# Two-layer fused cross-attention over 16 token chunks, pipelined as 32 units, with hand-written semaphores, float32r hi/lo splits and shared staging buffers

A Trainium2 kernel in raw Bass, reviewed for correctness before it was run.

## The reference

~~~python
import numpy as np
import jax
import jax.numpy as jnp
def _softmax(x, axis=-1):
    return jax.nn.softmax(x, axis=axis)
def _gelu(x):
    return jax.nn.gelu(x, approximate=True)
def _silu(x):
    return jax.nn.silu(x)
def _sigmoid(x):
    return jax.nn.sigmoid(x)
def _layernorm(x, axis=-1, eps=1e-05):
    m = jnp.mean(x, axis=axis, keepdims=True)
    v = jnp.var(x, axis=axis, keepdims=True)
    return (x - m) / jnp.sqrt(v + eps)
def _scatter_add(tgt, idx, src, axis=0):
    return tgt.at[idx].add(src)
def _segment_sum(src, seg, n):
    return jax.ops.segment_sum(src, seg, n)
kernel_name = 'mk_xattn_seq_d2_seqx_r4_90ccdf'
def setup_inputs(seed: int=0):
    np.random.seed(seed)
    _w = jnp.asarray
    def _rec_inputs():
        import jax
        import jax.numpy as jnp
        _rk = jax.random.key(seed)
        x = -0.0001233 + 1 * jax.random.normal(jax.random.fold_in(_rk, 1), (32, 256, 320), jnp.float32)
        _lenS = 256 - jax.random.randint(jax.random.fold_in(_rk, 7), (32,), 0, max(1, 256 // 4) + 1, jnp.int32)
        _lenS2 = 77 - jax.random.randint(jax.random.fold_in(_rk, 8), (32,), 0, max(1, 77 // 4) + 1, jnp.int32)
        _ctx_2048P = jax.random.normal(jax.random.fold_in(_rk, 11), (32, 16, 512), jnp.float32)
        _ctx_2048c = jax.random.dirichlet(jax.random.fold_in(_rk, 511), 0.3 * jnp.ones((16,), jnp.float32), (32, 77))
        _ctx_2048t = jnp.einsum('bsk,bkd->bsd', _ctx_2048c, _ctx_2048P)
        _ctx_2048t = _ctx_2048t * jax.lax.rsqrt(jnp.mean(jnp.square(_ctx_2048t)) + 1e-12) * 0.953939
        ctx_2048 = 0.00266749 + 0.998873 * (_ctx_2048t + 0.3 * jax.random.normal(jax.random.fold_in(_rk, 611), (32, 77, 512), jnp.float32))
        return (x, ctx_2048)
    x, ctx_2048 = _rec_inputs()
    def _L0_xattn_setup():
        import jax, jax.numpy as jnp
        import numpy as np
        B, S, C = (2, 1024, 320)
        CA = 512
        HEADS = 20
        HD = C // HEADS
        N_TXT, N_OBJ, N_OTH, N_IP = (77, 4, 4, 16)
        SCALE_OBJ = SCALE_OTH = SCALE_IP = 1.0
        RESCALE = 1.0
        def _heads(x):
            b, l, _ = x.shape
            return x.reshape(b, l, HEADS, HD).transpose(0, 2, 1, 3)
        def _merge(x):
            b, h, l, d = x.shape
            return x.transpose(0, 2, 1, 3).reshape(b, l, h * d)
        def _sdpa(q, k, v):
            scale = 1.0 / np.sqrt(HD).astype(np.float32)
            s = jnp.einsum('bhqd,bhkd->bhqk', q, k) * scale
            p = jax.nn.softmax(s, axis=-1)
            return jnp.einsum('bhqk,bhkd->bhqd', p, v)
        key = jax.random.key(seed)
        ks = jax.random.split(key, 16)
        g = lambda k, shp, fan: jax.random.normal(k, shp, jnp.float32) / np.sqrt(fan).astype(np.float32)
        return {'hidden_states': jax.random.normal(ks[0], (B, S, C), jnp.float32), 'encoder_hidden_states': jax.random.normal(ks[1], (B, N_TXT + N_OBJ + N_OTH + N_IP, CA), jnp.float32), 'to_q_w': g(ks[2], (C, C), C), 'to_k_w': g(ks[3], (CA, C), CA), 'to_v_w': g(ks[4], (CA, C), CA), 'to_k_object_w': g(ks[5], (CA, C), CA), 'to_v_object_w': g(ks[6], (CA, C), CA), 'to_k_others_w': g(ks[7], (CA, C), CA), 'to_v_others_w': g(ks[8], (CA, C), CA), 'to_k_ip_w': g(ks[9], (CA, C), CA), 'to_v_ip_w': g(ks[10], (CA, C), CA), 'to_out_w': g(ks[11], (C, C), C), 'to_out_b': jnp.zeros((C,), jnp.float32)}
    _L0_xattn_all = _L0_xattn_setup()
    _L0_xattn_in = {k: v for k, v in _L0_xattn_all.items() if k in ('to_q_w', 'to_k_w', 'to_v_w', 'to_k_object_w', 'to_v_object_w', 'to_k_others_w', 'to_v_others_w', 'to_k_ip_w', 'to_v_ip_w', 'to_out_w', 'to_out_b')}
    del _L0_xattn_all
    def _L1_xattn_setup():
        import jax, jax.numpy as jnp
        import numpy as np
        NUM_HEADS = 20
        TEXT_LEN = 77
        IP_SCALE = 1.0
        def _attend(q, k, v, sm_scale):
            scores = jnp.einsum('bhsd,bhld->bhsl', q, k) * sm_scale
            probs = jax.nn.softmax(scores, axis=-1)
            return jnp.einsum('bhsl,bhld->bhsd', probs, v)
        def _split_heads(x, h):
            b, s, c = x.shape
            return x.reshape(b, s, h, c // h).transpose(0, 2, 1, 3)
        def _merge_heads(x):
            b, h, s, d = x.shape
            return x.transpose(0, 2, 1, 3).reshape(b, s, h * d)
        key = jax.random.key(seed)
        ks = jax.random.split(key, 8)
        B, S, C, CC, L = (8, 1024, 320, 512, TEXT_LEN + 4)
        sd_q = 1.0 / np.sqrt(C)
        sd_kv = 1.0 / np.sqrt(CC)
        return {'hidden_states': jax.random.normal(ks[0], (B, S, C), jnp.float32), 'encoder_hidden_states': jax.random.normal(ks[1], (B, L, CC), jnp.float32), 'Wq': jax.random.normal(ks[2], (C, C), jnp.float32) * sd_q, 'Wk': jax.random.normal(ks[3], (C, CC), jnp.float32) * sd_kv, 'Wv': jax.random.normal(ks[4], (C, CC), jnp.float32) * sd_kv, 'Wk_ip': jax.random.normal(ks[5], (C, CC), jnp.float32) * sd_kv, 'Wv_ip': jax.random.normal(ks[6], (C, CC), jnp.float32) * sd_kv, 'Wo': jax.random.normal(ks[7], (C, C), jnp.float32) * sd_q, 'bo': jnp.zeros((C,), jnp.float32)}
    _L1_xattn_all = _L1_xattn_setup()
    _L1_xattn_in = {k: v for k, v in _L1_xattn_all.items() if k in ('Wq', 'Wk', 'Wv', 'Wk_ip', 'Wv_ip', 'Wo', 'bo')}
    del _L1_xattn_all
    return {'x': x, 'ctx_2048': ctx_2048, 'L0_xattn_to_q_w': _L0_xattn_in['to_q_w'], 'L0_xattn_to_k_w': _L0_xattn_in['to_k_w'], 'L0_xattn_to_v_w': _L0_xattn_in['to_v_w'], 'L0_xattn_to_k_object_w': _L0_xattn_in['to_k_object_w'], 'L0_xattn_to_v_object_w': _L0_xattn_in['to_v_object_w'], 'L0_xattn_to_k_others_w': _L0_xattn_in['to_k_others_w'], 'L0_xattn_to_v_others_w': _L0_xattn_in['to_v_others_w'], 'L0_xattn_to_k_ip_w': _L0_xattn_in['to_k_ip_w'], 'L0_xattn_to_v_ip_w': _L0_xattn_in['to_v_ip_w'], 'L0_xattn_to_out_w': _L0_xattn_in['to_out_w'], 'L0_xattn_to_out_b': _L0_xattn_in['to_out_b'], 'L1_xattn_Wq': _L1_xattn_in['Wq'], 'L1_xattn_Wk': _L1_xattn_in['Wk'], 'L1_xattn_Wv': _L1_xattn_in['Wv'], 'L1_xattn_Wk_ip': _L1_xattn_in['Wk_ip'], 'L1_xattn_Wv_ip': _L1_xattn_in['Wv_ip'], 'L1_xattn_Wo': _L1_xattn_in['Wo'], 'L1_xattn_bo': _L1_xattn_in['bo']}
def reference(x, ctx_2048, L0_xattn_to_q_w, L0_xattn_to_k_w, L0_xattn_to_v_w, L0_xattn_to_k_object_w, L0_xattn_to_v_object_w, L0_xattn_to_k_others_w, L0_xattn_to_v_others_w, L0_xattn_to_k_ip_w, L0_xattn_to_v_ip_w, L0_xattn_to_out_w, L0_xattn_to_out_b, L1_xattn_Wq, L1_xattn_Wk, L1_xattn_Wv, L1_xattn_Wk_ip, L1_xattn_Wv_ip, L1_xattn_Wo, L1_xattn_bo):
    import jax
    import jax.numpy as jnp
    def _L0_xattn_ref(hidden_states, encoder_hidden_states, to_q_w, to_k_w, to_v_w, to_k_object_w, to_v_object_w, to_k_others_w, to_v_others_w, to_k_ip_w, to_v_ip_w, to_out_w, to_out_b):
        import jax, jax.numpy as jnp
        import numpy as np
        B, S, C = (2, 1024, 320)
        CA = 512
        HEADS = 20
        HD = C // HEADS
        N_TXT, N_OBJ, N_OTH, N_IP = (77, 4, 4, 16)
        SCALE_OBJ = SCALE_OTH = SCALE_IP = 1.0
        RESCALE = 1.0
        def _heads(x):
            b, l, _ = x.shape
            return x.reshape(b, l, HEADS, HD).transpose(0, 2, 1, 3)
        def _merge(x):
            b, h, l, d = x.shape
            return x.transpose(0, 2, 1, 3).reshape(b, l, h * d)
        def _sdpa(q, k, v):
            scale = 1.0 / np.sqrt(HD).astype(np.float32)
            s = jnp.einsum('bhqd,bhkd->bhqk', q, k) * scale
            p = jax.nn.softmax(s, axis=-1)
            return jnp.einsum('bhqk,bhkd->bhqd', p, v)
        residual = hidden_states
        end = N_TXT
        ehs_txt = encoder_hidden_states[:, :end]
        ehs_obj = encoder_hidden_states[:, end:end + N_OBJ]
        ehs_oth = encoder_hidden_states[:, end + N_OBJ:end + N_OBJ + N_OTH]
        ehs_ip = encoder_hidden_states[:, end + N_OBJ + N_OTH:]
        q = _heads(hidden_states @ to_q_w)
        h_txt = _sdpa(q, _heads(ehs_txt @ to_k_w), _heads(ehs_txt @ to_v_w))
        h_obj = _sdpa(q, _heads(ehs_obj @ to_k_object_w), _heads(ehs_obj @ to_v_object_w))
        h_oth = _sdpa(q, _heads(ehs_oth @ to_k_others_w), _heads(ehs_oth @ to_v_others_w))
        h_ip = _sdpa(q, _heads(ehs_ip @ to_k_ip_w), _heads(ehs_ip @ to_v_ip_w))
        out = _merge(h_txt) + SCALE_OBJ * _merge(h_obj) + SCALE_OTH * _merge(h_oth) + SCALE_IP * _merge(h_ip)
        out = out @ to_out_w + to_out_b
        out = (out + residual) / RESCALE
        return out
    def _L1_xattn_ref(hidden_states, encoder_hidden_states, Wq, Wk, Wv, Wk_ip, Wv_ip, Wo, bo):
        import jax, jax.numpy as jnp
        import numpy as np
        NUM_HEADS = 20
        TEXT_LEN = 77
        IP_SCALE = 1.0
        def _attend(q, k, v, sm_scale):
            scores = jnp.einsum('bhsd,bhld->bhsl', q, k) * sm_scale
            probs = jax.nn.softmax(scores, axis=-1)
            return jnp.einsum('bhsl,bhld->bhsd', probs, v)
        def _split_heads(x, h):
            b, s, c = x.shape
            return x.reshape(b, s, h, c // h).transpose(0, 2, 1, 3)
        def _merge_heads(x):
            b, h, s, d = x.shape
            return x.transpose(0, 2, 1, 3).reshape(b, s, h * d)
        residual = hidden_states
        B, S, C = hidden_states.shape
        H = NUM_HEADS
        D = C // H
        sm_scale = 1.0 / jnp.sqrt(jnp.asarray(D, hidden_states.dtype))
        text = encoder_hidden_states[:, :TEXT_LEN, :]
        ip = encoder_hidden_states[:, TEXT_LEN:, :]
        q = _split_heads(hidden_states @ Wq.T, H)
        k = _split_heads(text @ Wk.T, H)
        v = _split_heads(text @ Wv.T, H)
        out_text = _merge_heads(_attend(q, k, v, sm_scale))
        k_ip = _split_heads(ip @ Wk_ip.T, H)
        v_ip = _split_heads(ip @ Wv_ip.T, H)
        out_ip = _merge_heads(_attend(q, k_ip, v_ip, sm_scale))
        out = out_text + IP_SCALE * out_ip
        out = out @ Wo.T + bo
        return out + residual
    x = _L0_xattn_ref(x, ctx_2048, L0_xattn_to_q_w, L0_xattn_to_k_w, L0_xattn_to_v_w, L0_xattn_to_k_object_w, L0_xattn_to_v_object_w, L0_xattn_to_k_others_w, L0_xattn_to_v_others_w, L0_xattn_to_k_ip_w, L0_xattn_to_v_ip_w, L0_xattn_to_out_w, L0_xattn_to_out_b)
    x = _L1_xattn_ref(x, ctx_2048, L1_xattn_Wq, L1_xattn_Wk, L1_xattn_Wv, L1_xattn_Wk_ip, L1_xattn_Wv_ip, L1_xattn_Wo, L1_xattn_bo)
    return x
_drawn_inputs = setup_inputs
def setup_inputs(seed=0):
    import zlib
    import numpy as np
    out = dict(_drawn_inputs(seed))
    spreads = {'L0_xattn_to_out_b': (0.0, 0.1), 'L1_xattn_bo': (0.0, 0.1)}
    factors = {}
    for name, (base, spread) in spreads.items():
        noise = np.random.default_rng([zlib.crc32(name.encode()), seed]).standard_normal(out[name].shape)
        drawn = base * np.exp(spread * noise) if base else spread * noise
        out[name] = jnp.asarray(drawn.astype(out[name].dtype))
    for name, factor in factors.items():
        out[name] = (out[name] * factor).astype(out[name].dtype)
    return out
~~~

## The kernel

A first version; none has passed the check yet.

The kernel runs both cross-attention layers over 16 chunks of 512 tokens each, as 32 units in a software pipeline spread over all five engines. Projections and scores use float32r operands split into high and low parts, which for the scores are stacked along the contraction rows. The softmax maximum enters as two extra rows (96 and 97), so one matmul yields shifted scores. Keys of a head pair fill 128-row tiles, with the leftover 26 keys packed into three remainder tiles. Layer 0 goes to a DRAM buffer that layer 1 reloads chunk by chunk.

~~~python
from contextlib import ExitStack
import numpy as np
import concourse.bass as bass
from concourse import mybir
F32 = mybir.dt.float32
F32R = mybir.dt.float32r
ALU = mybir.AluOpType
ACT = mybir.ActivationFunctionType
AX = mybir.AxisListType
NB, SQ, C, L, CC = 32, 256, 320, 77, 512
H, D = 20, 16
G = H // 2
TOK = NB * SQ
N = 512
NCH = TOK // N
NU = 2 * NCH
LK = L * 2
KW = 160
CUT = 128 - L
TAIL = L - CUT
REM = [[0, 1, 2, 3], [4, 5, 6], [7, 8, 9]]
MT = [128, 128, 64]
PR = 6
XR = 4
SEGS = [(0, 3), (3, 6), (6, 8), (8, 10)]
def slot(g):
    return g if g < 7 else g + 1
def constants():
    ident = np.eye(128, dtype=np.float32)
    ind = np.zeros((128, 13, 32), np.float32)
    for g in range(G):
        t = slot(g) // 4
        ind[:L, g, 2 * t] = 1.0
        ind[L:, g, 2 * t + 1] = 1.0
    mask = np.zeros((128, 24), np.float32)
    mask[:L, 0] = 1.0
    mask[L:, 1] = 1.0
    for t, groups in enumerate(REM):
        for j, g in enumerate(groups):
            ind[32 * j:32 * j + TAIL, 10 + t, 8 + j] = 1.0
            mask[32 * j:32 * j + TAIL, 2 + 2 * g + 1] = 1.0
    for p in range(2):
        mask[(np.arange(128) // 16) % 2 == p, 22 + p] = 1.0
    neg = np.zeros((2, KW), np.float32)
    neg[0, :L] = -1.0
    neg[1, L:LK] = -1.0
    return ident, ind.reshape(128, 13 * 32), mask, neg
class Lane:
    def __init__(self, sem):
        self.sem, self.n, self.queue, self.seen = sem, 0, [], {}
    def wait(self, *events):
        for ev in events:
            if ev is not None and self.seen.get(id(ev[0]), 0) < ev[1]:
                self.seen[id(ev[0])] = ev[1]
                self.queue.append(lambda e, ev=ev: e.wait_ge(ev[0], ev[1]))
    def do(self, fn):
        self.queue.append(fn)
    def mark(self, fn):
        self.n += 1
        self.queue.append(lambda e: fn(e).then_inc(self.sem, 1))
        return self.sem, self.n
    def play(self, eng):
        for fn in self.queue:
            fn(eng)
class Channel:
    def __init__(self, sem):
        self.sem, self.n = sem, 0
    def start(self, lane, dst, src):
        self.n += 16
        lane.do(lambda e: e.dma_start(dst, src).then_inc(self.sem, 16))
        return self.sem, self.n
def build(nc, a):
    with ExitStack() as ctx:
        def sb(name, shape, dt=F32):
            return ctx.enter_context(nc.sbuf_tensor(name, shape, dt))
        def sem(name):
            return ctx.enter_context(nc.semaphore(name))
        Wq = sb("Wq", [128, 6, C], F32R)
        Wo = sb("Wo", [128, 6, C], F32R)
        Wk = sb("Wk", [128, 2, 4, C], F32R)
        Wv = sb("Wv", [128, 2, 4, C], F32R)
        X32 = sb("X32", [128, XR, 3, N])
        XS = sb("XS", [128, 5, N], F32R)
        OS = sb("OS", [128, 5, N], F32R)
        R32 = sb("R32", [128, 3, N])
        CS = sb("CS", [128, 2, 4, LK], F32R)
        KnH = sb("KnH", [128, 3, 2, KW], F32R)
        KnL = sb("KnL", [128, 3, 2, KW], F32R)
        Kst = sb("Kst", [98, 2, G, 2, KW], F32R)
        QnH = sb("QnH", [128, 3, N], F32R)
        QnL = sb("QnL", [128, 3, N], F32R)
        Qst = sb("Qst", [98, 2, G, N], F32R)
        VA = sb("VA", [128, 2, 2, C])
        VR = sb("VR", [128, 2, 2, C])
        P = sb("P", [128, PR, N])
        ZT = sb("ZT", [128, N])
        MTs = ZT[0:H, :].bitcast(F32R)
        Mx = sb("Mx", [128, 4, 2, G])
        RM = sb("RM", [128, 4, 12])
        Zs = sb("Zs", [128, 4, 12, 2])
        Rg = sb("Rg", [128, 4, H])
        Rx = sb("Rx", [128, 4, C])
        C32 = Rx[:, :, :].rearrange("p a b -> p (a b)")[:, 0:4 * LK].rearrange("p (k n) -> p k n", k=4)
        ident = sb("ident", [128, 128])
        ind = sb("ind", [128, 13, 32])
        mask = sb("mask", [128, 24])
        neg = sb("neg", [128, KW])
        bias = sb("bias", [128, 2, 3])
        def bank(name):
            return ctx.enter_context(nc.psum_tensor(name, [128, N], F32))
        pO = [bank(f"pO{m}") for m in range(3)]
        pZ = bank("pZ")
        pS = [bank(f"pS{i}") for i in range(2)]
        pR = [bank(f"pR{i}") for i in range(2)]
        pe, act, dve, pool, sp = (Lane(sem(n)) for n in ("s_pe", "s_act", "s_dve", "s_pool", "s_sp"))
        d_const = Channel(sem("d_const"))
        d_w = Channel(sem("d_w"))
        d_x = [Channel(sem(f"d_x{i}")) for i in range(XR)]
        d_c = Channel(sem("d_c"))
        d_k = [Channel(sem(f"d_k{i}")) for i in range(2)]
        d_q = [Channel(sem(f"d_q{i}")) for i in range(2)]
        d_m = [Channel(sem(f"d_m{i}")) for i in range(2)]
        d_v = [Channel(sem(f"d_v{i}")) for i in range(2)]
        d_y = [Channel(sem(f"d_y{i}")) for i in range(XR)]
        ev = {}
        def get(*key):
            return ev.get(key)
        free = [None, None]
        turn = [0]
        def ring():
            b = turn[0] % 2
            turn[0] += 1
            pe.wait(free[b])
            return b
        def parts(m):
            return MT[m]
        def load_const():
            for dst, src in ((ident[:, :], a["ident"]), (ind[:, :, :].rearrange("p a b -> p (a b)"), a["ind"]),
                             (mask[:, :], a["mask"]), (neg[96:98, :], a["neg"]),
                             (bias[:, :, :].rearrange("p a b -> p (a b)"), a["bias"])):
                ev["const"] = d_const.start(sp, dst, src)
            z = [pool.mark(lambda e, T=T: e.memset(T[:, :, :, LK:KW].bitcast(F32), 0.0)) for T in (KnH, KnL)]
            z.append(pool.mark(lambda e: e.memset(VR[:, :, :, :], 0.0)))
            dve.wait(get("const"))
            for i in range(2):
                src = neg[96:98, :].rearrange("p (o n) -> p o n", o=1).broadcast_to([2, 2 * G, KW])
                ev["Kst const"] = dve.mark(lambda e, i=i, src=src: e.tensor_copy(
                    Kst[96:98, i, :, :, :].rearrange("p g b n -> p (g b) n"), src))
            ev["pads"] = z[-1]
        def load_weight(name, l, dst, k, users):
            stage = R32[:, :, :].rearrange("p a b -> p (a b)")[:, 0:k * C].rearrange("p (k c) -> p k c", k=k)
            sp.wait(get("stage free"))
            ev["W", name, l, "raw"] = d_w.start(sp, stage, a[f"{name}{l}"].rearrange("(k p) c -> p k c", p=128))
            act.wait(get("W", name, l, "raw"), users)
            h = act.mark(lambda e: e.activation(dst[0], stage, ACT.Copy))
            dve.wait(h, users, get("W", name, l, "raw"))
            ev["W", name, l] = dve.mark(lambda e: e.tensor_tensor(dst[1], stage, dst[0].bitcast(F32), ALU.subtract))
            ev["stage free"] = ev["W", name, l]
        def load_weight_tail(name, l, W, users):
            stage = R32[:, :, :].rearrange("p a b -> p (a b)")[:, 0:3 * C].rearrange("p (k c) -> p k c", k=3)
            sp.wait(get("stage free"))
            ev["W", name, l, "raw"] = d_w.start(sp, stage, a[f"{name}{l}"].rearrange("(k p) c -> p k c", p=128))
            act.wait(get("W", name, l, "raw"), users)
            h = act.mark(lambda e: e.activation(W[:, 0:3, :], stage, ACT.Copy))
            dve.wait(h, users, get("W", name, l, "raw"))
            ev["W", name, l] = dve.mark(lambda e: e.tensor_tensor(
                W[:, 3:6, :], stage, W[:, 0:3, :].bitcast(F32), ALU.subtract))
            ev["stage free"] = ev["W", name, l]
        def load_kvq(l):
            last = 16 * l - 1
            load_weight("Wk", l, (Wk[:, 0], Wk[:, 1]), 4, get("V pe", last, 1))
            load_weight("Wv", l, (Wv[:, 0], Wv[:, 1]), 4, get("V pe", last, 1))
            load_weight_tail("Wq", l, Wq, get("Q pe", last, 2))
        def load_o(l):
            load_weight_tail("Wo", l, Wo, get("out pe", 16 * l - 1, 2))
        def load_x(u):
            if u >= NU:
                return
            l, c, x = u // NCH, u % NCH, u % XR
            src = a["xT"] if l == 0 else a["y1"]
            sp.wait(get("stored", u - XR), get("stored", u - NCH) if l else None)
            cols = slice(c * N, c * N + N)
            d_x[x].start(sp, X32[:, x, 0:2, :], src[0:256, cols].rearrange("(k p) n -> p k n", p=128))
            ev["x", u] = d_x[x].start(sp, X32[0:64, x, 2, :], src[256:C, cols])
        def load_c(u):
            if u >= NU:
                return
            c = u % NCH
            sp.wait(get("C lo", u - 1), get("R pe", u - 3, 2))
            ev["c", u] = d_c.start(sp, C32,
                                   a["cT"][:, c * LK:c * LK + LK].rearrange("(k p) n -> p k n", p=128))
        def split_c(u):
            if u >= NU:
                return
            pool.wait(get("c", u), get("V pe", u - 1, 1))
            h = pool.mark(lambda e: e.tensor_copy(CS[:, 0], C32))
            pool.wait(h)
            ev["C lo", u] = pool.mark(lambda e: e.tensor_tensor(
                CS[:, 1], C32, CS[:, 0].bitcast(F32), ALU.subtract))
        def split_x(u):
            if u >= NU:
                return
            x = u % XR
            act.wait(get("x", u), get("Q pe", u - 1, 2))
            h = act.mark(lambda e: e.activation(XS[:, 0:2, :], X32[:, x, 0:2, :], ACT.Copy))
            t = act.mark(lambda e: e.activation(XS[0:64, 4, :], X32[0:64, x, 2, :], ACT.Copy))
            pool.wait(h, get("x", u), get("Q pe", u - 1, 2))
            ev["X lo", u] = pool.mark(lambda e: e.tensor_tensor(
                XS[:, 2:4, :], X32[:, x, 0:2, :], XS[:, 0:2, :].bitcast(F32), ALU.subtract))
            dve.wait(t, get("x", u), get("Q pe", u - 1, 2))
            ev["X tail", u] = dve.mark(lambda e: e.tensor_tensor(
                XS[64:128, 4, :], X32[0:64, x, 2, :], XS[0:64, 4, :].bitcast(F32), ALU.subtract))
        def project(out, W, S, c0, M):
            pairs = [(0, 0), (0, 2), (3, 0), (1, 1), (1, 3), (4, 1), (2, 4), (5, 4)]
            last = len(pairs) - 1
            for i, (w, s) in enumerate(pairs[:last]):
                pe.do(lambda e, i=i, w=w, s=s: e.matmul(out, W[:, w, c0:c0 + M], S[:, s, :], start=(i == 0), stop=False))
            w, s = pairs[last]
            return pe.mark(lambda e: e.matmul(out, W[:, w, c0:c0 + M], S[:, s, :], start=False, stop=True))
        SPLIT = [(0, 0), (0, 1), (1, 0)]
        def K(u, m):
            l, M = u // NCH, parts(m)
            pe.wait(get("C lo", u), get("W", "Wk", l))
            b = ring()
            out = pR[b][0:M, 0:LK]
            for k in range(4):
                for i, (w, s) in enumerate(SPLIT):
                    f = lambda e, k=k, w=w, s=s, i=i: e.matmul(
                        out, Wk[:, w, k, 128 * m:128 * m + M], CS[:, s, k, :],
                        start=(k == 0 and i == 0), stop=(k == 3 and i == 2))
                    if k == 3 and i == 2:
                        done = pe.mark(f)
                    else:
                        pe.do(f)
            src = out.rearrange("p (b n) -> p b n", b=2)
            act.wait(done, get("Kst", u - 1), get("const"))
            for p in range(2):
                h = act.mark(lambda e, p=p: e.activation(
                    KnH[0:M, m, :, p * L:p * L + L], src, ACT.Copy, scale=mask[0:M, 22 + p:23 + p]))
            dve.wait(h, get("Kst", u - 1), get("const"))
            for p in range(2):
                ev["Kn", u, m] = dve.mark(lambda e, p=p: e.scalar_tensor_tensor(
                    out=KnL[0:M, m, :, p * L:p * L + L], in0=src, scalar=mask[0:M, 22 + p:23 + p],
                    in1=KnH[0:M, m, :, p * L:p * L + L].bitcast(F32), op0=ALU.mult, op1=ALU.subtract))
            free[b] = ev["Kn", u, m]
        def stack(lane, ch, dst, hi, lo):
            for j in range(4):
                nm = 3 if j < 2 else 2
                for row, src in ((0, hi), (32, lo[0]), (64, lo[1])):
                    last = ch.start(lane, dst[row:row + 32, j:j + 4 * nm - 3:4].bitcast(F32),
                                    src[32 * j:32 * j + 32, 0:nm].bitcast(F32))
            return last
        def k_stack(u):
            kb = u % 2
            sp.wait(get("Kn", u, 2), get("S pe", u - 2, 12), get("pads"))
            hi, lo = (T[:, :, :, :].rearrange("p m b n -> p m (b n)") for T in (KnH, KnL))
            ev["Kst", u] = stack(sp, d_k[kb], Kst[:, kb].rearrange("p g b n -> p g (b n)"), hi, (hi, lo))
        def V(u, b):
            l, vb = u // NCH, u % 2
            pe.wait(get("C lo", u), get("W", "Wv", l))
            r = ring()
            out = pR[r][0:L, 0:C]
            for k in range(4):
                for i, (s, w) in enumerate(SPLIT):
                    f = lambda e, k=k, w=w, s=s, i=i: e.matmul(
                        out, CS[:, s, k, b * L:b * L + L], Wv[:, w, k, :],
                        start=(k == 0 and i == 0), stop=(k == 3 and i == 2))
                    if k == 3 and i == 2:
                        ev["V pe", u, b] = pe.mark(f)
                    else:
                        pe.do(f)
            act.wait(get("V pe", u, b), get("PV", u - 2, 12))
            ev["V", u, b] = free[r] = act.mark(lambda e: e.activation(VA[0:L, vb, b, :], out, ACT.Copy))
        def v_place(u):
            vb = u % 2
            sp.wait(get("V", u, 1), get("pads"), get("PV", u - 2, 12))
            d_v[vb].start(sp, VA[L:128, vb, :, :], VA[0:CUT, vb, :, :])
            for j in range(4):
                moved = d_v[vb].start(sp, VR[32 * j:32 * j + TAIL, vb, :, :], VA[CUT:L, vb, :, :])
            pool.wait(moved, get("const"))
            for b in range(2):
                for T, c0, gs in ((VA, 0, 0), (VR, 2, 2)):
                    t = T[:, vb, b, :].rearrange("p (g h d) -> p g h d", h=2, d=D)
                    if gs:
                        w = mask[:, 2:22].rearrange("p (g h o) -> p g h o", h=2, o=1)
                    else:
                        w = mask[:, 0:2].rearrange("p (g h o) -> p g h o", g=1, o=1)
                    w = w.broadcast_to([128, G, 2, D])
                    ev["V ready", u] = pool.mark(lambda e, t=t, w=w: e.tensor_tensor(t, t, w, ALU.mult))
        def Q(u, m):
            l, M = u // NCH, parts(m)
            pe.wait(get("X lo", u), get("X tail", u), get("W", "Wq", l))
            b = ring()
            out = pR[b][0:M, :]
            ev["Q pe", u, m] = project(out, Wq, XS, 128 * m, M)
            act.wait(get("Q pe", u, m), get("Qst", u - 1))
            h = act.mark(lambda e: e.activation(QnH[0:M, m, :], out, ACT.Copy))
            dve.wait(h, get("Qst", u - 1))
            free[b] = ev["Qn", u, m] = dve.mark(lambda e: e.tensor_tensor(
                QnL[0:M, m, :], out, QnH[0:M, m, :].bitcast(F32), ALU.subtract))
        def q_stack(u):
            qb = u % 2
            sp.wait(get("Qn", u, 2), get("S pe", u - 2, 12))
            ev["Qst", u] = stack(sp, d_q[qb], Qst[:, qb], QnH[:, :, :], (QnL[:, :, :], QnH[:, :, :]))
        def X(u, i):
            qb, qt, (g0, g1) = u % 2, i // 4, SEGS[i % 4]
            n = g1 - g0
            pe.wait(get("Qst", u), get("Kst", u))
            b = ring()
            for g in range(g0, g1):
                f = lambda e, g=g: e.matmul(
                    pR[b][:, (g - g0) * LK:(g - g0 + 1) * LK], Qst[0:96, qb, g, qt * 128:qt * 128 + 128],
                    Kst[0:96, qb, g, qt // 2, 0:LK], start=(g == g0), stop=True, skip_group_check=True)
                if g == g1 - 1:
                    done = pe.mark(f)
                else:
                    pe.do(f)
            dve.wait(done, get("MT pe", u - 1))
            free[b] = ev["X", u, i] = dve.mark(lambda e: e.tensor_reduce(
                Mx[:, qt, :, g0:g1].rearrange("p h g -> p g h"),
                pR[b][:, 0:n * LK].rearrange("p (g h k) -> p g h k", h=2, k=L), AX.X, ALU.max))
        def max_rows(u):
            qb = u % 2
            pe.wait(get("X", u, 15), get("const"))
            b = ring()
            for qt in range(4):
                f = lambda e, qt=qt: e.transpose(pR[b][0:H, qt * 128:qt * 128 + 128],
                                                 Mx[:, qt, :, :].rearrange("p h g -> p (h g)"), ident[:, :])
                if qt == 3:
                    ev["MT pe", u] = pe.mark(f)
                else:
                    pe.do(f)
            act.wait(get("MT pe", u), get("Zt pe", u - 2))
            free[b] = ev["MT", u] = act.mark(lambda e: e.activation(MTs, pR[b][0:H, :], ACT.Copy))
            sp.wait(get("MT", u), get("S pe", u - 2, 12))
            for p in range(2):
                ev["M rows", u] = d_m[qb].start(sp, Qst[96 + p:97 + p, qb, :, :].bitcast(F32), ZT[G * p:G * p + G, :])
        def S(u, t):
            qb, i = u % 2, 13 * u + t
            bank = pS[i % 2]
            pe.wait(get("Qst", u), get("Kst", u), get("M rows", u), get("Kst const"), get("pads"), get("P", i - 2))
            if t < G:
                work = [(0, 128, t, 0, 128)]
                rows = 128
            else:
                work = [(32 * j, 32, g, 128, KW) for j, g in enumerate(REM[t - G])]
                rows = 32 * len(work)
            todo = [(b, w) for b in range(2) for w in work]
            for n, (b, (r0, rn, g, k0, k1)) in enumerate(todo):
                lhs, rhs = Kst[:, qb, g, b, k0:k1], Qst[:, qb, g, b * SQ:b * SQ + SQ]
                if t >= G:
                    lhs, rhs = lhs.bitcast(F32), rhs.bitcast(F32)
                f = lambda e, b=b, r0=r0, rn=rn, lhs=lhs, rhs=rhs: e.matmul(
                    bank[r0:r0 + rn, b * SQ:b * SQ + SQ], lhs, rhs, start=True, stop=True)
                if n == len(todo) - 1:
                    ev["S pe", u, t] = pe.mark(f)
                else:
                    pe.do(f)
            act.wait(get("S pe", u, t), get("PV tile", i - PR))
            ev["P", i] = act.mark(lambda e: e.activation(P[0:rows, i % PR, :], bank[0:rows, :], ACT.Exp,
                                                         scale=float(D) ** -0.5))
        def PV(u, tiles):
            vb = u % 2
            pe.wait(get("V ready", u), get("const"), get("O free", u - 1), get("Z free", u - 1))
            pe.wait(*[get("P", 13 * u + t) for t in tiles])
            byb, zs = [[], []], []
            for t in tiles:
                sl = (13 * u + t) % PR
                full = t < G
                groups = [t] if full else REM[t - G]
                rows = 128 if full else 32 * len(groups)
                for b in range(2):
                    for g in groups:
                        V_ = VA if full else VR
                        byb[b].append((g % 4, lambda e, g=g, b=b, V_=V_, rows=rows, sl=sl, full=full: e.matmul(
                            pO[g // 4][32 * (g % 4):32 * (g % 4) + 32, b * SQ:b * SQ + SQ],
                            V_[0:rows, vb, b, 32 * g:32 * g + 32], P[0:rows, sl, b * SQ:b * SQ + SQ],
                            start=(full and b == 0), stop=True, skip_group_check=True)))
                q = slot(t) % 4 if full else t - G
                zs.append((q, lambda e, q=q, rows=rows, sl=sl, t=t: e.matmul(
                    pZ[32 * q:32 * q + 32, :], ind[0:rows, t, :], P[0:rows, sl, :],
                    start=(t < 4), stop=True, skip_group_check=True)))
            todo = byb[0] + byb[1] + zs
            for q, f in todo[:-1]:
                pe.do(f)
            done = pe.mark(todo[-1][1])
            for t in tiles:
                ev["PV tile", 13 * u + t] = done
                ev["PV", u, t] = done
        def z_copy(u):
            act.wait(get("PV", u, 12), get("M rows", u + 1))
            ev["Z free", u] = act.mark(lambda e: e.activation(ZT[:, :], pZ[:, :], ACT.Copy))
        def z_turn(u):
            pe.wait(get("Z free", u), get("const"))
            b = ring()
            for qt in range(4):
                f = lambda e, qt=qt: e.transpose(pR[b][:, qt * 128:qt * 128 + 128],
                                                 ZT[:, qt * 128:qt * 128 + 128], ident[:, :])
                if qt == 3:
                    ev["Zt pe", u] = pe.mark(f)
                else:
                    pe.do(f)
            z = pR[b][:, :].rearrange("p (q j c) -> p q j c", q=4, j=4)
            dve.wait(get("Zt pe", u), get("R pe", u - 1, 2))
            r = dve.mark(lambda e: e.tensor_copy(RM[:, :, :].rearrange("p q (t j) -> p q t j", t=3), z[:, :, 0:3, 8:12]))
            zv = Zs[:, :, :, :].rearrange("p q (t j) h -> p q t j h", t=3)
            even = z[:, :, :, 0:5:2].rearrange("p q j t -> p q t j")
            odd = z[:, :, :, 1:6:2].rearrange("p q j t -> p q t j")
            dve.do(lambda e: e.tensor_copy(zv[:, :, :, :, 0], even))
            dve.wait(r)
            s = dve.mark(lambda e: e.tensor_tensor(zv[:, :, :, :, 1], odd,
                                                   RM[:, :, :].rearrange("p q (t j) -> p q t j", t=3), ALU.add))
            free[b] = s
            dve.wait(s)
            rg = Rg[:, :, :].rearrange("p q (g h) -> p q g h", h=2)
            dve.do(lambda e: e.reciprocal(rg[:, :, 0:7, :], Zs[:, :, 0:7, :]))
            r = dve.mark(lambda e: e.reciprocal(rg[:, :, 7:10, :], Zs[:, :, 8:11, :]))
            dve.wait(r, get("C lo", u + 2))
            wide = Rg[:, :, :].rearrange("p q (h o) -> p (q h) o", o=1).broadcast_to([128, 4 * H, D])
            ev["Rg", u] = dve.mark(lambda e: e.tensor_copy(Rx[:, :, :].rearrange("p q (h d) -> p (q h) d", d=D), wide))
        def R(u, m):
            M = parts(m)
            pe.wait(get("Rg", u))
            b = ring()
            for qt in range(4):
                f = lambda e, qt=qt: e.transpose(pR[b][0:M, qt * 128:qt * 128 + 128],
                                                 Rx[:, qt, 128 * m:128 * m + M], ident[:, :])
                if qt == 3:
                    ev["R pe", u, m] = pe.mark(f)
                else:
                    pe.do(f)
            act.wait(get("R pe", u, m), get("O lo", u - 1, m), get("stage free"))
            free[b] = act.mark(lambda e: e.activation(R32[0:M, m, :], pR[b][0:M, :], ACT.Copy))
            dve.wait(free[b])
            o = dve.mark(lambda e: e.tensor_tensor(R32[0:M, m, :], pO[m][0:M, :], R32[0:M, m, :], ALU.mult))
            if m == 2:
                ev["O free", u] = o
            act.wait(o, get("out pe", u - 1, 2))
            s = m if m < 2 else 4
            h = act.mark(lambda e: e.activation(OS[0:M, s, :], R32[0:M, m, :], ACT.Copy))
            lane, dst = (pool, OS[:, 2 + m, :]) if m < 2 else (dve, OS[64:128, 4, :])
            lane.wait(h, get("out pe", u - 1, 2))
            ev["O lo", u, m] = lane.mark(lambda e: e.tensor_tensor(
                dst, R32[0:M, m, :], OS[0:M, s, :].bitcast(F32), ALU.subtract))
            if m == 2:
                ev["stage free"] = ev["O lo", u, 2]
        def out(u, m):
            l, M, x = u // NCH, parts(m), u % XR
            pe.wait(*[get("O lo", u, i) for i in range(3)], get("W", "Wo", l))
            b = ring()
            ev["out pe", u, m] = project(pR[b][0:M, :], Wo, OS, 128 * m, M)
            dve.wait(get("out pe", u, m), get("X lo", u), get("X tail", u), get("const"))
            free[b] = ev["Y", u, m] = dve.mark(lambda e: e.scalar_tensor_tensor(
                out=X32[0:M, x, m, :], in0=pR[b][0:M, :], scalar=bias[0:M, l, m:m + 1],
                in1=X32[0:M, x, m, :], op0=ALU.add, op1=ALU.add))
        def store(u):
            l, c, x = u // NCH, u % NCH, u % XR
            dst = a["y1"] if l == 0 else a["out"]
            cols = slice(c * N, c * N + N)
            sp.wait(get("Y", u, 2))
            d_y[x].start(sp, dst[0:256, cols].rearrange("(k p) n -> p k n", p=128), X32[:, x, 0:2, :])
            ev["stored", u] = d_y[x].start(sp, dst[256:C, cols], X32[0:64, x, 2, :])
        def period(u):
            old, new = u >= 1, u + 1 < NU
            def Xs(*ids):
                if new:
                    for i in ids:
                        X(u + 1, i)
            if old:
                z_copy(u - 1)
            S(u, 0)
            if new:
                K(u + 1, 0)
            if old:
                z_turn(u - 1)
            S(u, 1)
            if new:
                K(u + 1, 1)
            if old:
                R(u - 1, 0)
            if new:
                K(u + 1, 2)
                k_stack(u + 1)
            S(u, 2)
            if old:
                R(u - 1, 1)
            if new:
                Q(u + 1, 0)
            S(u, 3)
            if old:
                R(u - 1, 2)
            load_c(u + 2)
            if new:
                Q(u + 1, 1)
                Q(u + 1, 2)
                q_stack(u + 1)
            PV(u, [0, 1, 2, 3])
            S(u, 4)
            if new:
                V(u + 1, 0)
            S(u, 5)
            if new:
                V(u + 1, 1)
                v_place(u + 1)
            S(u, 6)
            split_c(u + 2)
            split_x(u + 2)
            S(u, 7)
            PV(u, [4, 5, 6, 7])
            S(u, 8)
            Xs(0, 1)
            S(u, 9)
            Xs(2, 3)
            S(u, 10)
            Xs(4, 5)
            S(u, 11)
            Xs(6, 7)
            S(u, 12)
            Xs(8, 9)
            PV(u, [8, 9, 10, 11, 12])
            Xs(10, 11, 12, 13, 14, 15)
            if old:
                out(u - 1, 0)
            if new:
                max_rows(u + 1)
            if old:
                out(u - 1, 1)
                out(u - 1, 2)
                store(u - 1)
            load_x(u + 3)
        load_const()
        load_c(0)
        load_x(0)
        load_kvq(0)
        split_c(0)
        load_c(1)
        split_x(0)
        load_x(1)
        load_x(2)
        for m in range(3):
            K(0, m)
        k_stack(0)
        for m in range(3):
            Q(0, m)
        q_stack(0)
        V(0, 0)
        V(0, 1)
        v_place(0)
        split_c(1)
        split_x(1)
        load_o(0)
        for i in range(16):
            X(0, i)
        max_rows(0)
        for u in range(NU):
            period(u)
            if u == NCH - 2:
                load_kvq(1)
            if u == NCH:
                load_o(1)
        last = NU - 1
        z_copy(last)
        z_turn(last)
        for m in range(3):
            R(last, m)
        for m in range(3):
            out(last, m)
        store(last)
        for u in range(NU - XR, NU):
            sp.wait(get("stored", u))
        block = ctx.enter_context(nc.Block())
        @block.tensor
        def _(eng):
            pe.play(eng)
        @block.scalar
        def _(eng):
            act.play(eng)
        @block.vector
        def _(eng):
            dve.play(eng)
        @block.gpsimd
        def _(eng):
            pool.play(eng)
        @block.sync
        def _(eng):
            sp.play(eng)
def kernel(**inputs):
    import concourse.bacc as _bacc
    from concourse.bass_utils import run_bass_kernel_spmd as _run
    x = np.asarray(inputs["x"])
    ctx = np.asarray(inputs["ctx_2048"])
    def dup(w):
        return np.ascontiguousarray(np.concatenate([w, w[256:320]], axis=0))
    def column(b):
        out = np.zeros((128, 3), np.float32)
        out[:, 0], out[:, 1], out[0:64, 2] = b[0:128], b[128:256], b[256:320]
        return out
    ident, ind, mask, neg = constants()
    w = {k: np.asarray(v) for k, v in inputs.items()}
    arrays = {
        "xT": np.ascontiguousarray(x.reshape(TOK, C).T),
        "cT": np.ascontiguousarray(ctx.reshape(NB * L, CC).T),
        "Wq0": dup(w["L0_xattn_to_q_w"]),
        "Wk0": np.ascontiguousarray(w["L0_xattn_to_k_w"]),
        "Wv0": np.ascontiguousarray(w["L0_xattn_to_v_w"]),
        "Wo0": dup(w["L0_xattn_to_out_w"]),
        "Wq1": dup(w["L1_xattn_Wq"].T),
        "Wk1": np.ascontiguousarray(w["L1_xattn_Wk"].T),
        "Wv1": np.ascontiguousarray(w["L1_xattn_Wv"].T),
        "Wo1": dup(w["L1_xattn_Wo"].T),
        "bias": np.concatenate([column(w["L0_xattn_to_out_b"]), column(w["L1_xattn_bo"])], axis=1),
        "ident": ident,
        "ind": ind,
        "mask": mask,
        "neg": neg,
    }
    nc = _bacc.Bacc("TRN2", target_bir_lowering=False, num_devices=1)
    aps = {k: nc.dram_tensor(f"in_{k}", v.shape, F32, kind="ExternalInput").ap() for k, v in arrays.items()}
    aps["y1"] = nc.dram_tensor("y1", (C, TOK), F32, kind="Internal").ap()
    aps["out"] = nc.dram_tensor("out_0", (C, TOK), F32, kind="ExternalOutput").ap()
    build(nc, aps)
    r = _run(nc, [{f"in_{k}": v for k, v in arrays.items()}], core_ids=[0])
    got = r.results[0]["out_0"]
    return np.ascontiguousarray(np.asarray(got).T).reshape(NB, SQ, C)
~~~

## The check

The check is the build for the chip, then a run in the instruction-level simulator with its race detector on. The run must end, and the outputs must be finite and agree with the reference within bounds. The ways it can end:

A. it passes
B. a data race: two accesses to the same memory (SBUF, PSUM or DRAM) that nothing orders, a PSUM bank conflict among them
C. a semaphore race: a wait that different increments can meet, or an increment or clear that is not ordered with a wait and can change what the wait sees
D. deadlock or hang: instructions wait on each other for ever, whether the build finds the cycle, the simulator stops, or the run times out
E. NaN or inf turns up in an output or on the way
F. wrong values: finite, but they differ from the reference by more than the check allows
G. a read of memory that was never written or still holds another tile's data, or an access out of bounds
H. the build refuses the kernel: no space, an operand or instruction that the hardware rules do not allow, or a check of the builder such as low-precision accumulation
I. the chip stops the program with an error

## The review, before the run

**Order and deadlock.** Every `wait` names an event already traced, and each lane plays its queue in trace order. A cycle is therefore impossible. The real danger is `get` returning None because an event is traced too late.

- `P` ring: `S(u,t)` needs `PV tile` i-6. S(u,0) needs tile 7 of u-1, S(u,6) needs tile 0 of u, and S(u,12) needs tile 6 of u. All are traced earlier.
- `PV(u,[0..3])` follows `z_copy(u-1)` and `R(u-1,2)`, so `Z free` and `O free` exist.
- `pS`: `get("P", i - 2)` guards both banks.
- `pR`: `ring()` waits for the last reader. Where ACT and DVE both read, as in K and Q, DVE waits on `h` first, so the two never share the bank at once.

**Aliased buffers.**
- `C32` lies in `Rx`. `load_c(u+2)` waits on `R pe` of u-1, and `z_turn(u)` waits on `C lo` of u+2 before writing. Safe.
- `MTs` lies in `ZT`. `max_rows(u)` waits on `Zt pe` of u-2, and `z_copy(u)` waits on `M rows` of u+1. At `max_rows(1)` there is no explicit wait for the row DMA of unit 0. PE waited for it in `S(0,0)`, before `MT pe` of 1, so it is ordered.
- `R32` is also the weight stage. `stage free` names only the DVE reader for m=2, while Pool reads m=0 and 1. At `load_kvq(1)`, SP has already passed `store(13)`, which waits on Y, then on `out pe`, then on all three `O lo`. `load_o(1)` is covered by `store(15)` in the same way.
- Layer 1 weights wait on `V pe`, `Q pe` and `out pe` of unit 15, all traced by then.

**DMA semaphores.** Each wait asks for the full count of a batch: 80 on `d_const`, 192 per unit on `d_k` and `d_q`, 80 on `d_v`. A channel's next batch starts only after the consumers of its previous one. `y1` reloads wait on `stored` of u-16.

**PSUM bits.** In `PV`, `start` is set once per bank and quadrant, by the full tile at b=0. The b=1 half then finds clear bits and overwrites, and remainder tiles accumulate. `pZ` starts at t=0..3, one per quadrant. The Trainium skill's page "PSUM — Partial Sum Buffer" describes this quadrant-wise zero region. X uses the same idiom over 462 columns.

**Indices.** CUT is 51 and TAIL is 26. Padded remainder columns give exp(0)=1 against zero rows of `VR` and `ind`. Slots 0..6 and 8..10 match `Zs[:, :, 0:7]` and `8:11`. `REM[t][j]` lands at slot 4t+j. The stack slices give j, j+4 and j+8, and the unwritten rows 64..127 of `KnH` at m=2 are never read. The tail stacking of `W` and `XS` gives every hi/lo product.

**Numerics.** Three products recover nearly fp32 scores. The rounded maximum is the same number in full and remainder tiles, so it cancels. `PV` and the denominators use plain fp32.

**Space.** The tensors total 212,344 bytes per partition against 208 KiB, or 212,992. All eight PSUM banks are used. It fits, with about 640 bytes to spare for anything the builder reserves.

**Least trust.** The build rules deserve it, above all the `M rows` DMA. Its destination is `Qst[96 + p:97 + p, qb, :, :]`, shaped [1,10,512], and its source is `ZT[G * p:G * p + G, :]`, shaped [10,512]. Element counts agree and the element order is right, but a strict shape check would refuse it. V's float32r stationary operand has 77 columns and, for b=1, an odd start; all moving counts are even. Bitcasting both DMA sides to F32 avoids a cast on the SP queue. The remainder and PV matmuls use plain fp32 for 32-column tiles at partitions up to 96, which the page "TensorE: Matmul & The Clock Gate" lists as legal.

No unordered pair was found.

A 60%, B 6%, C 2%, D 2%, E 3%, F 7%, G 3%, H 16%, I 1%

Forecast: A

## The result

The version read memory that it had not written, or went out of bounds.

~~~text
RuntimeError: Attempt to read data for sbuf tensor neg (id: 33) accessed memory that's uninitialized
~~~

## The repair

A later version passed the same check. Against the failing version:

~~~diff
--- before.py
+++ after.py
@@ -124,7 +124,7 @@
         d_y = [Channel(sem(f"d_y{i}")) for i in range(XR)]
         ev = {}
         def get(*key):
-            return ev.get(key)
+            return ev.get(key if len(key) > 1 else key[0])
         free = [None, None]
         turn = [0]
         def ring():
~~~

## Why

The fault is in the lookup of events. Events with a single name are stored under a plain string, as in `ev["const"] = d_const.start(sp, dst, src)`, `ev["pads"] = z[-1]`, `ev["Kst const"]` and `ev["stage free"]`. The lookup is `def get(*key):` with `return ev.get(key)`. A star argument is always a tuple, so `get("const")` looks for `("const",)`. That key is never stored, and the result is None.

Events with several parts are not affected. `ev["x", u]` stores the tuple `("x", u)`, and `get("x", u)` looks up that same tuple.

`Lane.wait` then hides the miss. It acts only `if ev is not None`, so a None adds no instruction to the queue. Every wait on a single name disappears: eight calls of `get("const")`, three of `get("pads")`, three of `get("stage free")` and one of `get("Kst const")`.

The tool's message comes from the first of them. In `load_const`, SP starts five constant loads, and the load into `neg[96:98, :]` is the fourth. Next comes `dve.wait(get("const"))`, which was meant to hold DVE until `d_const` reaches 80, five loads at 16 each. It adds nothing.

So the first entry in DVE's queue is the `tensor_copy` into `Kst[96:98, i, :, :, :]` for i=0, whose source is `neg[96:98, :]`. Only the two copies of that loop read `neg`, and neither waits for anything. DVE reads before the load has landed, and the simulator reports `sbuf tensor neg` as uninitialized.

The repair changes one line: `return ev.get(key if len(key) > 1 else key[0])`. A single name is now looked up as the string under which it was stored, so all fifteen calls find their event once it has been recorded. This is a cure: DVE now waits for the full 80 before it reads `neg`. The first `get("stage free")` still returns None, rightly, because the stage has no earlier user. Nothing else differs between the two versions.

The same line also restores waits that the message does not name. `mask`, `ident`, `ind` and `bias` had no wait on `d_const` in any lane. In `load_kvq(0)`, SP's queue held three weight loads in a row into overlapping parts of `R32`, with no wait for the conversions in between.

Other lost waits were implied by other counts. In unit 0, `K` waits for `C lo`, a later count on Pool's semaphore than the memsets behind `pads`. `k_stack` waits for `Kn`, a later count on DVE's semaphore than the copies behind `Kst const`.

The evidence does not settle which of the remaining lost waits would have failed next, or whether as a race, a further uninitialized read or wrong values. The failing run stopped at `neg`. A version that mended only that one wait was not run.

## On a chip

It could do harm on a chip too, though this was not run there: if DVE ran before the load landed, it would copy whatever bytes `neg` held into rows 96 and 97 of `Kst`, which the code writes only once, so the maximum shift could be wrong in all 32 units. The Trainium skill's page "DMA: Bandwidth & Descriptors" says that only the full completion count shows that a DMA's data has landed. The unordered weight loads into `R32` could also mix weights, which rests on the code alone.

## The review in hindsight

The review came close when it wrote "The real danger is `get` returning None because an event is traced too late." It took late tracing as the only way to get None, and assumed without checking that the lookup key equals the stored key. Its opening line, "Every `wait` names an event already traced", rests on that assumption.

The later line "Each wait asks for the full count of a batch: 80 on `d_const`" counted a wait that never enters any queue. The remark that "`stage free` names only the DVE reader" likewise reasoned about a wait that did not exist, although the `store` waits on which it relied for Pool do exist.

Running `get("const")` by hand would have shown it. `def get(*key):` makes `("const",)`, `load_const` stores `"const"`, and `Lane.wait` skips None. The first DVE entry then reads `neg` with no wait in front.

The review placed the least trust in the `M rows` DMA. The repaired version passed with that line unchanged.

## What to carry to other kernels

Where a kernel looks up its waits by name, evaluate one lookup of each key form by hand, the single name as well as the compound one, and compare it with the key used at the store. A helper that silently drops a missing event turns a lookup error into a missing wait, so work out the wait entry that reaches the queue instead of trusting the call. Begin with the first instruction of each engine and name the wait that orders it behind the load of its operands.
